# A change to a kernel

A Trainium2 kernel in raw Bass. Each change is traced through the code before it is run; then its result is given, and at the end why.

## The inputs

The reference program's inputs, by name, type and shape:

~~~text
x: float32 [2, 512, 128]
cond_1024: float32 [2, 128]
mask_Bx1x1xS_ff0: float32 [2, 1, 1, 512]
L0_cond_w_q: float32 [128, 128]
L0_cond_b_q: float32 [128]
L0_cond_w_k: float32 [128, 128]
L0_cond_b_k: float32 [128]
L0_cond_w_v: float32 [128, 128]
L0_cond_b_v: float32 [128]
L0_cond_w_o: float32 [128, 128]
L0_cond_b_o: float32 [128]
L0_cond_w_f1: float32 [128, 512]
L0_cond_b_f1: float32 [512]
L0_cond_w_f2: float32 [512, 128]
L0_cond_b_f2: float32 [128]
L0_cond_w_ada: float32 [128, 768]
L0_cond_b_ada: float32 [768]
L0_attn_qkv_w: float32 [192, 128]
L0_attn_qkv_alpha: float32 [192, 1]
L0_attn_bias_q: float32 [1, 16, 1, 1]
L0_attn_bias_k: float32 [1, 16, 1, 1]
L0_attn_q_alpha: float32 [1, 16, 1, 1]
L0_attn_q_zp: float32 [1, 16, 1, 1]
L0_attn_k_alpha: float32 [1, 16, 1, 1]
L0_attn_k_zp: float32 [1, 16, 1, 1]
L0_attn_v_alpha: float32 [1, 16, 1, 1]
L0_attn_v_zp: float32 [1, 16, 1, 1]
L0_attn_attn_alpha: float32 [1, 16, 1, 1]
L0_attn_attn_zp: float32 [1, 16, 1, 1]
L0_attn_proj_w: float32 [128, 64]
L0_attn_proj_b: float32 [128]
L0_attn_proj_alpha: float32 [128, 1]
L0_cond2_c_attn_w: float32 [128, 384]
L0_cond2_c_attn_b: float32 [384]
L0_cond2_c_proj_w: float32 [128, 128]
L0_cond2_c_proj_b: float32 [128]
L0_cond2_uk_w: float32 [128, 128]
L0_cond2_uk_b: float32 [128]
L0_cond2_uv_w: float32 [128, 128]
L0_cond2_uv_b: float32 [128]
L0_ffn_wqkv: float32 [2, 128, 1536]
L0_ffn_q_scale: float32 [2, 64]
L0_ffn_k_scale: float32 [2, 64]
L0_ffn_wo: float32 [2, 512, 128]
L0_ffn_ln_g: float32 [2, 128]
L0_ffn_ln_b: float32 [2, 128]
L0_ffn_w1: float32 [2, 128, 682]
L0_ffn_b1: float32 [2, 682]
L0_ffn_w2: float32 [2, 341, 128]
L0_ffn_b2: float32 [2, 128]
~~~

## The kernel

This version passes the check below. Parts that the changes do not touch are left out, as marked.

~~~python
from contextlib import ExitStack
import numpy as np
import concourse.bass as bass
from concourse import mybir
F32 = mybir.dt.float32
F16 = mybir.dt.float16
BF16 = mybir.dt.bfloat16
U8 = mybir.dt.uint8
U16 = mybir.dt.uint16
ALU = mybir.AluOpType
ACT = mybir.ActivationFunctionType
X = mybir.AxisListType.X
P = 128
B, S, D = 2, 512, 128
TB = S // P
T = B * TB
H = 16
HD = D // H
# ... lines 19 to 24 left out
DH, DHD, WINDOW, DEPTH = 8, 64, 64, 2
INNER = DH * DHD
HID = int(D * 4 * 2 / 3)
# ... lines 28 to 49 left out
def build(nc, d, out):
    with ExitStack() as ctx:
# ... lines 52 to 57 left out
        sem = Semaphores()
        count = {}
        def signal(ins, name, n=1):
# ... lines 61 to 63 left out
        ps = ctx.enter_context(nc.psum_tensor("ps", [P, 8, 512], F32))
# ... lines 65 to 69 left out
        next_row = cst[:, 2 * P + 256:3 * P + 256]
        next_tile = cst[:, 3 * P + 256:4 * P + 256]
        ident = cst[:, 0:P]
# ... lines 73 to 77 left out
        rope = sb("rope", [P, 4, TB, DHD])
# ... lines 79 to 84 left out
        staged = sb("staged", [P, 2, 1024], F16)
        o_tok = sb("o_tok", [P, T, D])
        small = {}
        def sm(name, n=T):
            if name not in small:
                small[name] = sb("s_" + name, [P, n])
            return small[name][:, :]
# ... lines 92 to 144 left out
        qkvD = carve([T, 3 * INNER], start=0)
        qTD = carve([INNER // P, T * P])
        kTD = carve([INNER // P, T * P])
        oTD = carve([INNER // P, T * P])
        sqD = oTD.rearrange("p a b -> p (a b)").rearrange("p (n c) -> p n c", n=TB)
        probTD = carve([2, 512])
        gateT = carve([2, 512], start=0)
        hidTD = carve([3, T * P], start=8192)
# ... lines 153 to 156 left out
        w_h1 = sb("w_h1", [P, DEPTH, 2 * HID])
        w_h2 = sb("w_h2", [P, DEPTH, 3, D])
        ropeL = sb("ropeL", [P, 4, TB, DHD])
        TURN = {n: i for i, n in enumerate(("a", "ao", "m", "b", "bo", "c", "co", "d0", "e0", "d1", "e1"))}
# ... lines 161 to 171 left out
        def twice_a(engine, b, copy):
            for i, (pad, pairs) in enumerate(((padq, ((0, 1), (2, 3))), (padk, ((0, 2), (1, 3))))):
                a = pad[:, TB * b:TB * b + TB, :].rearrange("p t (h s e) -> p t h s e", s=4, e=HD)
                for (src, dst), name in zip(pairs, ("highA", "lowA")):
                    engine.wait_ge(sem[name], 2 * b + i + 1)
                    copy(a[:, :, :, dst, :], a[:, :, :, src, :]).then_inc(sem[f"twiceA{b}"], 1)
        def keys_and_values_b(engine, b, copy):
            r = slice(TB * b, TB * b + TB)
# ... lines 180 to 182 left out
            for i in range(2):
                copy(pads[:, :, :, i, :], k).then_inc(sem[f"kvB{b}"], 1)
            copy(vB[:, r, :, 0:HQ], v).then_inc(sem[f"kvB{b}"], 1)
# ... lines 186 to 191 left out
        def again_c(engine, b, copy):
            for k, (pad, slots) in enumerate(((padqC, Q_SLOTS), (padkC, K_SLOTS))):
                a = pad[:, TB * b:TB * b + TB, :].rearrange("p t (h s) -> p t h s", h=H)
                for i in range(2):
                    engine.wait_ge(sem["partC"], 6 * b + 3 * k + i + 1)
                    first = slots[i][0]
                    for c in slots[i][1:]:
                        copy(a[:, :, :, c:c + HD], a[:, :, :, first:first + HD]).then_inc(sem[f"againC{b}"], 1)
        def place(tile):
            return {3: (0, 0), 2: (1, 0), 0: (1, 384), 1: (2, 0)}[tile]
        def at(tile):
# ... lines 203 to 213 stand in the diff
            return ps[:, 6 * (u % 2):6 * (u % 2) + 2, 0:256].rearrange("p j (a k) -> p j a k", k=P)
        def rope_terms(engine, t0, n, i, t1, t2, step):
            q = qkvD[:, t0:t0 + n, 512 * i:512 * i + 512].rearrange("p t (h c) -> p t h c", h=DH)
            def tab(k, a, w):
                return ropeL[:, k, t0 % TB:t0 % TB + n, a:a + w].unsqueeze(2).to_broadcast([P, n, DH, w])
            step(engine.tensor_tensor(t1, q, tab(2 * i, 0, 64), ALU.mult))
            step(engine.tensor_tensor(t2[:, :, :, 0:32], q[:, :, :, 32:64], tab(2 * i + 1, 0, 32), ALU.mult))
            step(engine.tensor_tensor(t2[:, :, :, 32:64], q[:, :, :, 0:32], tab(2 * i + 1, 32, 32), ALU.mult))
            return engine.tensor_tensor(q if i == 0 else t1, t1, t2, ALU.add)
        def scale_k(engine, t0, n, t1):
# ... lines 224 to 229 stand in the diff
            return a.unsqueeze(2).to_broadcast([P, a.shape[1], k])
        block = ctx.enter_context(nc.Block())
        @block.sync
        def _(sp):
# ... lines 234 to 252 left out
            load(rope[:, :, :, :], d["rope"].rearrange("k (t p) c -> p k t c", p=P), "w2_in")
            load(b1T[:, :, :], d["b1T"], "w3_in")
            for l in range(DEPTH):
                load(w_d1[:, l, :], d["wqkv"][l], "w3_in")
                load(w_do[:, l, :, :], d["wo"][l].rearrange("(c p) n -> p c n", p=P), "w3_in")
                load(w_h1[:, l, :], d["w1"][l], "w3_in")
                load(w_h2[:, l, 0:2, :], d["w2"][l, 0:2 * P].rearrange("(c p) n -> p c n", p=P), "w3_in")
                load(w_h2[0:HID - 2 * P, l, 2, :], d["w2"][l, 2 * P:HID], "w3_in")
# ... lines 261 to 265 left out
        def _(pool):
            def step(ins, name="pool_step"):
                pool.wait_ge(sem[name], signal(ins, name))
# ... lines 269 to 275 left out
            for b in range(B):
                pool.wait_ge(sem["hfA"], b + 1)
                r = slice(TB * b, TB * b + TB)
                nc.gpsimd.tensor_tensor(vA[:, r, :, 0:HD], z[:, r, 2 * D:3 * D].rearrange("p t (h e) -> p t h e", e=HD),
                                        sm("one", T * H).rearrange("p (t h) -> p t h", h=H)[:, r, :].unsqueeze(3)
                                        .to_broadcast([P, TB, H, HD]), ALU.mult).then_inc(sem["vA"], 1)
# ... lines 282 to 317 left out
            mask = maskT[:, :].unsqueeze(2).unsqueeze(3).to_broadcast([P, T, H, 1])
# ... lines 319 to 324 left out
            for b in range(B):
                pool.wait_ge(sem["qC"], b + 1)
                r = slice(TB * b, TB * b + TB)
                nc.gpsimd.tensor_tensor(zsq[:, r, D:2 * D], z[:, r, 0:D], per_tile(img[:, b, 0:D], TB), ALU.mult)\
                    .then_inc(sem["zimg"], 1)
                nc.gpsimd.tensor_copy(vC[:, r, :, 0:HD], z[:, r, 2 * D:3 * D].rearrange("p t (h e) -> p t h e", e=HD))\
# ... lines 331 to 338 stand in the diff
                if t % TB:
# ... lines 340 to 348 stand in the diff
                        if u % 2 == 0:
                            mixed_values(l, TB * b + u // 2)
                        pool.wait_ge(sem["ratesD"], U + 1)
                        rs = sm("rsD", 16)[:, 4 * (U % 4):4 * (U % 4) + 4]
                        nc.gpsimd.tensor_tensor(prob_d(U), prob_d(U), per_row(rs, P), ALU.mult).then_inc(sem["normD"], 1)
        @block.scalar
        def _(act):
# ... lines 356 to 360 left out
            def squares(src, t, out, name):
                nc.scalar.activation(wide["sq"][:, t, :], src[:, t, :], ACT.Square, accum_out=sm(out)[:, t:t + 1])\
# ... lines 363 to 392 left out
            def copy_half(p, half, rows=P):
                act.wait_ge(sem["turned"], 2 * TURN[p] + half + 1)
                nc.scalar.activation(uT[0:rows, half * 512:half * 512 + 512], ps[0:rows, 6 + half, :], ACT.Copy)\
                    .then_inc(sem["turned_copied"], 1)
            def copy_shifted(l, half):
                c = half * 512
                act.wait_ge(sem["turned"], 2 * TURN[f"d{l}"] + half + 1)
                nc.scalar.activation(uT[0:64, c:c + 512], ps[0:64, 6 + half, :], ACT.Copy)
                nc.scalar.activation(uT[64:P, c + 1:c + 512], ps[64:P, 6 + half, 0:511], ACT.Copy)\
                    .then_inc(sem["turned_copied"], 1)
# ... lines 403 to 438 left out
            for n in range(B * 4 * TB):
                for half in range(2):
# ... lines 441 to 443 left out
                    nc.scalar.activation(prob[:, n % 2, half * 1024:half * 1024 + 1024],
                                         ps[:, 2 * half:2 * half + 2, :], ACT.Exp,
                                         scale=HD ** -0.5).then_inc(sem["expA"], 1)
# ... lines 447 to 450 left out
            for half in range(2):
                for t in range(TB * half, TB * half + TB):
# ... lines 453 to 455 left out
                    nc.scalar.activation(wide["sq"][:, 4 * (t % 2):4 * (t % 2) + 4, :].rearrange("p a b -> p (a b)"),
                                         hid1[:, t, :], ACT.Square, accum_out=sm("f2")[:, t:t + 1]).then_inc(sem["f2"], 1)
                for g in range(4 * half, 4 * half + 4):
                    act.wait_ge(sem["h1_T"], g + 1)
                    nc.scalar.activation(hid1T[:, g % 4, (g // 4) * 512:(g // 4) * 512 + 512],
                                         ps[:, 6 + g % 2, :], ACT.Copy).then_inc(sem["h1_uT"], 1)
# ... lines 462 to 466 left out
            def codes_half(m):
# ... lines 468 to 470 left out
                copy_codes(lambda o, a: nc.scalar.activation(o, a, ACT.Copy), m, 0).then_inc(sem["ptcB0"], 1)
            for n in range(B * H):
                for j in range(4):
# ... lines 474 to 478 left out
                    nc.scalar.activation(prob[:, n % 2, j * 512:j * 512 + 512], ps[:, j, :], ACT.Exp,
                                         bias=sm("nmB", 8)[:, c:c + 1],
                                         accum_out=sm("sumB", 8)[:, c:c + 1]).then_inc(sem["expB"], 1)
# ... lines 482 to 489 left out
            for n in range(B * H + 1):
                b, h = divmod(n, H)
                if n < B * H:
                    for i, qt in enumerate((3, 2, 0, 1)):
# ... lines 494 to 499 left out
                        nc.scalar.activation(probC[:, n % 2, at(qt):at(qt) + w], ps[:, bank, col:col + w], ACT.Exp,
                                             bias=nmx[:, TB * b + qt, h:h + 1]).then_inc(sem["expC"], 1)
                if n >= 1:
# ... lines 503 to 510 left out
                    nc.scalar.activation(prob_t(m), ps[:, 3:5, :].rearrange("p a b -> p (a b)"), ACT.Copy).then_inc(sem["ptC_A"], 1)
                if n >= 1 and n % H == 0:
                    b = n // H - 1
                    act.wait_ge(sem["imx"], b + 1)
                    nc.scalar.activation(eimg[:, TB * b:TB * b + TB, :], simg[:, TB * b:TB * b + TB, :], ACT.Exp)\
# ... lines 516 to 518 left out
            for l in range(DEPTH):
                def squares_d(b):
                    r = slice(TB * b, TB * b + TB)
                    act.wait_ge(sem["devD"], B * l + b + 1)
                    nc.scalar.activation(sqL[:, r, :], devL[:, r, :], ACT.Square).then_inc(sem["lnsq"], 1)
                def roots_d(b):
# ... lines 525 to 534 stand in the diff
                    act.wait_ge(sem["d_mm"], T * l + t + 1)
                    k = 3 * (t % 2)
                    nc.scalar.activation(qkvD[:, t, :], ps[:, k:k + 3, :].rearrange("p a b -> p (a b)"), ACT.Copy)\
                        .then_inc(sem["d_ev"], 1)
                    if t >= TB:
                        act.wait_ge(sem["d_ss"], T * l + t - 3)
                    act.wait_ge(sem["d_ev"], T * l + t + 1)
# ... lines 542 to 583 stand in the diff
                gates(0, 0)
                gates(0, 1)
                squares_d(1)
# ... lines 587 to 592 left out
        def _(dve):
            V = nc.vector
            def step(ins, name="dve_step"):
                dve.wait_ge(sem[name], signal(ins, name))
            def free(ins, name="dve_step"):
                signal(ins, name)
# ... lines 599 to 602 left out
            def mul(o, a, b, name="dve_step"):
                step(V.tensor_tensor(o, a, b, ALU.mult), name)
            def add(o, a, b, name="dve_step"):
                step(V.tensor_tensor(o, a, b, ALU.add), name)
            def ts(o, a, s1, op1, s2=None, op2=None, name="dve_step"):
# ... lines 608 to 611 left out
            def stt(o, a, s1, b, op1, op2, name="dve_step"):
                step(V.scalar_tensor_tensor(out=o, in0=a, scalar=s1, in1=b, op0=op1, op1=op2), name)
            def total(o, a, name="dve_step"):
# ... lines 615 to 648 left out
            def modulate(p, sc, sh):
# ... lines 650 to 653 left out
                for b in range(B):
# ... lines 655 to 657 left out
                    dve.wait_ge(sem["dve_step"], count["dve_step"])
# ... lines 659 to 701 left out
            def put_o(l, t):
                dve.wait_ge(sem["pvD"], T * 2 * l + 2 * t + 2)
                free(V.tensor_copy(oTD[:, :, t * P:t * P + P], ps[:, 4 + t % 2, :].rearrange("p (a b) -> p a b", b=P)),
                     "o_D")
# ... lines 706 to 825 left out
            def scale_b(b):
                if b == 0:
                    dve.wait_ge(sem["dve_step"], count["dve_step"])
# ... lines 829 to 874 left out
            for n in range(B * H + 5):
                if n < B * H:
                    for half in range(2):
# ... lines 878 to 881 left out
                        free(V.tensor_reduce(sm("nmB", 8)[:, c:c + 2], ps[:, 2 * half:2 * half + 2, :], X, ALU.max,
                                             negate=True), "maxB")
# ... lines 884 to 956 left out
            for n in range(B * H + 4):
# ... lines 958 to 979 left out
                if 1 <= n <= B * H:
# ... lines 981 to 986 left out
                    free(V.tensor_copy(prob_v(m), ps[:, 5, 0:256]), "ptC_V")
                if n in (H + 2, B * H + 2):
                    b = n // H - 1
                    r = slice(TB * b, TB * b + TB)
                    dve.wait_ge(sem["eimg"], b + 1)
                    mul(o_tok[:, r, :].rearrange("p t (h e) -> p t h e", e=HD),
                        img[:, b, D:2 * D].rearrange("p (h e) -> p h e", e=HD).unsqueeze(1).to_broadcast([P, TB, H, HD]),
                        eimg[:, r, :].unsqueeze(3).to_broadcast([P, TB, H, HD]))
                g = (n - 6) // 4
                if n >= 6 and (n - 6) % 4 == 0:
                    dve.wait_ge(sem["pvC"], g + 1)
                    free(V.tensor_copy(oT[:, g % 2, :], ps[:, 6, :]), "oT_C")
                if n >= 7 and (n - 7) % 4 == 0:
# ... lines 1000 to 1003 left out
                    if g % 4 == 3:
# ... lines 1005 to 1008 left out
                        ob = o_tok[:, TB * b:TB * b + TB, :].rearrange("p t (h e) -> p t h e", e=HD)
                        add(ob, ob, outC[:, :, :, 0:HD])
                        mul(ob, ob, outC[:, :, :, HD].unsqueeze(3).to_broadcast([P, TB, H, HD]), "ocn")
            f, h = wide["u"], wide["x1"]
            def send(b):
                step(V.tensor_copy(h[:, TB * b:TB * b + TB, 0:64], f[:, TB * b:TB * b + TB, 0:64]), "f_mid")
# ... lines 1015 to 1021 stand in the diff
            dn, dq8 = sm("dn", 16 * T), sm("dq8", 8 * T)
            for l in range(DEPTH):
                step(V.memset(uT[64:P, 0:T * P:512], 0.0), "constants")
                for i, name in ((0, "q_scale"), (2, "k_scale")):
                    s_ = v_(name)[:, l * DHD:(l + 1) * DHD]
                    mul(ropeL[:, i], rope[:, i], per_tile(s_, TB))
                    for a in range(2):
                        mul(ropeL[:, i + 1, :, 32 * a:32 * a + 32], rope[:, i + 1, :, 32 * a:32 * a + 32],
                            per_tile(s_[:, 32 - 32 * a:64 - 32 * a], TB),
                            name="dve_step")
                def norms(t):
                    dve.wait_ge(sem["d_sq"], T * l + t + 1)
                    free(V.tensor_reduce(sm("dss", 16 * T)[:, 16 * t:16 * t + 16],
                                         sqD[:, t % TB, :].rearrange("p (n c) -> p n c", c=DHD), X, ALU.add), "d_ss")
                def factors(b):
                    dve.wait_ge(sem["d_n"], B * l + b + 1)
                    d_ = dn[:, 64 * b:64 * b + 64]
                    ts(d_, d_, 1e-12, ALU.max)
# ... lines 1040 to 1061 stand in the diff
                    ts(sm("s1")[:, r], sm("s1")[:, r], 1.0 / D, ALU.mult)
                    step(V.tensor_tensor(devL[:, r, :], h[:, r, :], per_row(sm("s1")[:, r]), ALU.subtract), "devD")
                def variance(b):
                    r = slice(TB * b, TB * b + TB)
                    dve.wait_ge(sem["lnsq"], B * l + b + 1)
                    total(sm("var")[:, r], sqL[:, r, :])
                    ts(sm("var")[:, r], sm("var")[:, r], 1.0 / D, ALU.mult, 1e-5, ALU.add, "lnvar")
                def normalise(b):
                    r = slice(TB * b, TB * b + TB)
                    dev = devL[:, r, :]
                    dve.wait_ge(sem["lnstd"], B * l + b + 1)
                    recip(sm("std")[:, r], sm("std")[:, r])
                    for t in range(TB * b, TB * b + TB):
                        free(V.scalar_tensor_tensor(out=devL[:, t, :], in0=devL[:, t, :], scalar=sm("std")[:, t:t + 1],
# ... lines 1076 to 1143 stand in the diff
                    r = slice(TB * b, TB * b + TB)
                    dve.wait_ge(sem["g_mm"], B * l + b + 1)
                    step(V.tensor_tensor(f[:, r, :], f[:, r, :], ps[:, 5 - b, :].rearrange("p (t c) -> p t c", t=TB),
                                         ALU.add), "g_ev")
                    add(f[:, r, :], f[:, r, :], per_tile(v_("b2")[:, l * D:(l + 1) * D], TB), "f_ready")
# ... lines 1149 to 1155 stand in the diff
                gated(0, 1)
                variance(1)
# ... lines 1158 to 1164 left out
        def _(pe):
            M = nc.tensor.matmul
            def transposes(p, src, rows=P, tiles=range(T)):
                for t in tiles:
                    ins = nc.tensor.transpose(ps[0:rows, 6 + t // 4, (t % 4) * P:(t % 4) * P + P], src(t), ident)
                    if t % 4 == 3:
                        ins.then_inc(sem["turned"], 1)
            def project(p, lhs, rhs, n, chunks=1):
                for t in range(T):
                    if t % 4 == 0 and p != "f":
                        pe.wait_ge(sem["turned_copied"], 2 * TURN[p] + t // 4 + 1)
                    if t >= 6:
                        pe.wait_ge(sem["taken"], projected(p, t - 6))
                    for c in range(chunks):
                        ins = M(ps[:, t % 6, 0:n], lhs(t, c), rhs(c), start=(c == 0), stop=(c == chunks - 1))
                    ins.then_inc(sem["projected"], 1)
            def keep_busy(n):
                for _ in range(n):
                    M(ps[:, 5, :], ones16[:, :], ones16[:, 0:1].to_broadcast([P, 512]), start=True, stop=True)
# ... lines 1184 to 1359 left out
            for b in range(B):
                M(ps[:, 2 + b, 0:2 * D], cond_b[:, b, :], w_img[:, :], start=True, stop=True).then_inc(sem["imgP"], 1)
# ... lines 1362 to 1424 left out
            for n in range(B * H + 4):
# ... lines 1426 to 1435 left out
                if n + 1 < B * H:
                    s_c(n + 1, slice(0, 1))
# ... lines 1438 to 1446 left out
            transposes("co", lambda t: o_tok[:, t, :])
# ... lines 1448 to 1450 left out
            for l in range(DEPTH):
                for t in range(T):
# ... lines 1453 to 1461 left out
                    if t % TB == 0:
                        pe.wait_ge(sem["turned_copied"], 2 * TURN[f"d{l}"] + t // TB + 1)
                        if l == 0:
                            pe.wait_ge(sem["taken"], projected("co", T - 1))
                    if t >= 2:
                        pe.wait_ge(sem["d_ev"], T * l + t - 1)
# ... lines 1468 to 1502 stand in the diff
                          start=True, stop=False)
                    for a in range(2):
                        for half in range(2):
                            for j in range(2):
                                r, pair = slice(64 * j, 64 * j + 64), 2 * (u % 2) + a
                                q = qTD[r, pair, t * P + WINDOW * half:t * P + WINDOW * half + WINDOW]
                                o = scores_d(u)[WINDOW * half:WINDOW * half + WINDOW, j, a, :]
                                k = kTD[r, pair, t * P:t * P + P]
                                if half == 0:
                                    if t % TB:
                                        M(o[:, WINDOW:P], q, kTD[r, pair, t * P - WINDOW:t * P], start=False, stop=False)
                                    o, k = o[:, 0:WINDOW], k[:, 0:WINDOW]
                                ins = M(o, q, k, start=False, stop=(a == 1))
                    ins.then_inc(sem["sD"], 1)
                def pv_d(t, v):
                    for half in range(2):
                        rows = slice(0, WINDOW if half == 0 and t % TB == 0 else P)
                        for a in range(2):
                            for j in range(2):
                                pair, c = 2 * (v % 2) + a, P * (2 * j + a) + WINDOW * half
                                values = 2 * INNER * half + DHD * (2 * pair + j)
                                o = P * pair + WINDOW * half
# ... lines 1525 to 1565 stand in the diff
                def hidden(b, c):
# ... lines 1567 to 1576 stand in the diff
                    pe.wait_ge(sem["hg"], 3 * (B * l + b + 1))
                    for tt in range(TB):
                        for c in range(3):
                            w = CHUNK[c]
                            ins = M(ps[:, 5 - b, tt * P:tt * P + P], hidTD[0:w, c, 512 * b + tt * P:512 * b + tt * P + P],
# ... lines 1582 to 1585 left out
                shift_rows(1)
# ... lines 1587 to 1593 left out
def rope_tables():
# ... lines 1595 to 1601 left out
    scale = (base[None, :] ** power[:, None]).astype(f)
# ... lines 1603 to 1605 left out
    return np.stack([both(cos * scale, cos * scale), both(-sin * scale, sin * scale),
# ... lines 1607 to 1650 left out
~~~

## The check

Each version is built for the chip and then run in the instruction-level simulator with its race detector on. The run must end, and the outputs must be finite and agree with the reference within bounds. A version can fail by a data race, a semaphore race, a deadlock, NaN or inf, wrong values, a read of memory that it has not written, or a refusal by the build. The simulator fills memory that was never written with NaN and refuses most reads of bytes that still belong to an earlier tile. The race detector takes semaphore waits and drains, with what follows from them, as order. Queue order serves between TensorE's matmuls and transposes, except in the row-tile case below; on another engine it does not order a compute instruction's write after an earlier compute instruction's read, whatever the distance. It also counts as data races, when nothing orders them, two engines on one PSUM bank and 32-partition quadrant, reads included; two matmuls from different row tiles of one tiling mode into one bank and quadrant; and two Pool instructions in which different Q7 cores both read or both write the same 16 partitions, the cores being counted from each operand's start partition. A wait on an engine's compute instruction covers its earlier compute instructions. Most reads of SBUF or PSUM bytes last written under another tensor's name are refused, padding included.

## Change 1, to the kernel above

~~~diff
--- before.py
+++ after.py
@@ -203,11 +203,16 @@
             bank, col = place(tile)
             return 512 * bank + col
         nmx, simg, eimg = (sm(n, T * H).rearrange("p (t h) -> p t h", h=H) for n in ("nmx", "simg", "eimg"))
-        S_BANKS = (0, 1, 6, 7)
         devL = o_tok[:, :, :]
         sqL = staged[:, :, :].bitcast(F32).rearrange("p a (b c) -> p (a b) c", c=D)
-        def evacuate_qk(copy, b, i):
-            return copy((qTD, kTD)[i // 4][:, i % 4, b * 512:b * 512 + 512], ps[:, S_BANKS[i % 4], :])
+        UNITS = 2 * T
+        PIECES = 4
+        def turned_piece(p, i):
+            return (kTD, qTD)[i // 2][:, 2 * (i % 2):2 * (i % 2) + 2, 2 * P * p:2 * P * p + 2 * P]
+        def shifted_d(b):
+            return ps[:, 7, 0:256] if b else ps[:, 1, 256:512]
+        def spare_d(s):
+            return ps[:, 6 * s:6 * s + 2, 256:512]
         def prob_d(U):
             return (wide["sq"], wide["dev"])[U // 2 % 2][:, 4 * (U % 2):4 * (U % 2) + 4, :]
         def scores_d(u):
@@ -224,6 +229,10 @@
             k = qkvD[:, t0:t0 + n, 512:1024].rearrange("p t (h c) -> p t h c", h=DH)
             factor = sm("dn", 16 * T)[:, 16 * t0:16 * t0 + 16 * n].rearrange("p (t k h) -> p t k h", t=n, k=2)[:, :, 1, :]
             return engine.tensor_tensor(k, t1, factor.unsqueeze(3).to_broadcast([P, n, DH, DHD]), ALU.mult)
+        def rotated_k(p):
+            if p == 0:
+                return kTD[:, 0, :].rearrange("p (t h c) -> p t h c", t=2, h=DH)
+            return kTD[:, 2:4, 512:1024].rearrange("p t (h c) -> p t h c", h=DH)
         def per_tile(a, n=T):
             return a.unsqueeze(1).to_broadcast([P, n, a.shape[1]])
         def per_row(a, k=D):
@@ -331,8 +340,7 @@
                     .then_inc(sem["vC"], 1)
             again_c(pool, 1, nc.gpsimd.tensor_copy)
             def mixed_values(l, t):
-                b = t // TB
-                pool.wait_ge(sem["qkT_D"], 8 * (B * l + b) + 4)
+                pool.wait_ge(sem["qkT_D"], PIECES * (T // 2 * l + t // 2 + 1))
                 if T * l + t:
                     pool.wait_ge(sem["normD"], 2 * (T * l + t))
                 step(nc.gpsimd.tensor_copy(qkvD[0:WINDOW, t, 0:INNER], qkvD[0:WINDOW, t, 2 * INNER:3 * INNER]), "mixD")
@@ -340,9 +348,9 @@
                     step(nc.gpsimd.tensor_copy(qkvD[WINDOW:P, t, 0:INNER], qkvD[WINDOW:P, t - 1, 2 * INNER:3 * INNER]), "mixD")
             for l in range(DEPTH):
                 pool.wait_ge(sem["d_dn"], B * l + 1)
-                for t in (0, 2):
-                    r1 = qTD[:, t // 2, :].rearrange("p (t h c) -> p t h c", t=2, h=DH)
-                    scale_k(nc.gpsimd, t, 2, r1).then_inc(sem["rope0"], 1)
+                for p in range(2):
+                    pool.wait_ge(sem["ropeK"], 2 * l + p + 1)
+                    scale_k(nc.gpsimd, 2 * p, 2, rotated_k(p)).then_inc(sem["keys0"], 1)
                 for b in range(B):
                     for u in range(TB * 2):
                         U = T * 2 * l + TB * 2 * b + u
@@ -525,10 +533,10 @@
                     r = slice(TB * b, TB * b + TB)
                     act.wait_ge(sem["lnvar"], B * l + b + 1)
                     nc.scalar.activation(sm("std")[:, r], sm("var")[:, r], ACT.Sqrt).then_inc(sem["lnstd"], 1)
-                def turned_qk(b):
-                    for i in range(8):
-                        act.wait_ge(sem["qkT_D"], 8 * (B * l + b) + i + 1)
-                        evacuate_qk(lambda o, a: nc.scalar.activation(o, a, ACT.Copy), b, i).then_inc(sem["qk_ev"], 1)
+                def turned_qk(p, i, s):
+                    n = PIECES * (T // 2 * l + p) + (i if p else (i + 2) % 4)
+                    act.wait_ge(sem["qkT_D"], n + 1)
+                    nc.scalar.activation(turned_piece(p, i), spare_d(s), ACT.Copy).then_inc(sem["qk_ev"], 1)
                 for t in range(T):
                     if t in (0, 2):
                         copy_shifted(l, t // 2)
@@ -542,42 +550,42 @@
                     nc.scalar.activation(sqD[:, t % TB, :], qkvD[:, t, 0:2 * INNER], ACT.Square).then_inc(sem["d_sq"], 1)
                     if t in (TB, T - 1):
                         if t == T - 1:
-                            turned_qk(0)
+                            for k, i in enumerate((2, 3, 0, 1)):
+                                turned_qk(0, i, 1 - k % 2)
                         b = t // (T - 1)
                         act.wait_ge(sem["d_ss"], T * l + TB * (b + 1))
                         nc.scalar.activation(sm("dn", 16 * T)[:, 64 * b:64 * b + 64], sm("dss", 16 * T)[:, 64 * b:64 * b + 64],
                                              ACT.Sqrt).then_inc(sem["d_n"], 1)
-                for b in range(B):
-                    for u in range(TB * 2 + 2):
-                        U = T * 2 * l + TB * 2 * b + u
-                        if u == TB * 2 and b == 0:
-                            turned_qk(1)
-                        if u < TB * 2:
-                            act.wait_ge(sem["maxD"], U + 1)
-                            if U >= 4:
-                                act.wait_ge(sem["ptD"], U - 3)
-                            for k in range(4):
-                                j, a = divmod(k, 2)
-                                c = 4 * (U % 4) + k
-                                h = 8 * (TB * b + u // 2) + 4 * (u % 2) + 2 * a + j
-                                nc.scalar.activation(prob_d(U)[:, k, :], scores_d(u)[:, j, a, :], ACT.Exp,
-                                                     scale=sm("dq8", 8 * T)[:, h:h + 1], bias=sm("nbD", 16)[:, c:c + 1],
-                                                     accum_out=sm("sumD", 16)[:, c:c + 1]).then_inc(sem["expD"], 1)
-                        if b == 1 and u == 6:
-                            squares_d(0)
-                        if u >= 2:
-                            v = u - 2
-                            act.wait_ge(sem["ptD"], U - 1)
-                            if U >= 4:
-                                act.wait_ge(sem["pvD"], U - 3)
-                            nc.scalar.activation(probTD[:, v % 2, :], ps[:, 2 + v % 2, :], ACT.Copy).then_inc(sem["ptcD"], 1)
+                for u in range(UNITS + 2):
+                    U = UNITS * l + u
+                    if u < UNITS:
+                        act.wait_ge(sem["maxD"], U + 1)
+                        if U >= 4:
+                            act.wait_ge(sem["ptD"], U - 3)
+                        for k in range(4):
+                            j, a = divmod(k, 2)
+                            c = 4 * (U % 4) + k
+                            h = 8 * (u // 2) + 4 * (u % 2) + 2 * a + j
+                            nc.scalar.activation(prob_d(U)[:, k, :], scores_d(u)[:, j, a, :], ACT.Exp,
+                                                 scale=sm("dq8", 8 * T)[:, h:h + 1], bias=sm("nbD", 16)[:, c:c + 1],
+                                                 accum_out=sm("sumD", 16)[:, c:c + 1]).then_inc(sem["expD"], 1)
+                    if u < UNITS - 4:
+                        turned_qk(u // 4 + 1, u % 4, u % 2)
+                    if u == UNITS - 1:
+                        squares_d(0)
+                    if u >= 2:
+                        v = u - 2
+                        act.wait_ge(sem["ptD"], U - 1)
+                        if U >= 4:
+                            act.wait_ge(sem["pvD"], U - 3)
+                        nc.scalar.activation(probTD[:, v % 2, :], ps[:, 2 + v % 2, :], ACT.Copy).then_inc(sem["ptcD"], 1)
                 def gates(b, c):
                     q = 3 * (B * l + b) + c
                     w = CHUNK[c]
                     act.wait_ge(sem["e_mm"], q + 1)
                     if q >= 2:
                         act.wait_ge(sem["hg"], q - 1)
-                    nc.scalar.activation(gateT[0:w, q % 2, :], ps[0:w, 2 * (c % 2), :], ACT.Gelu,
+                    nc.scalar.activation(gateT[0:w, q % 2, :], ps[0:w, 2 - 2 * (c % 2), :], ACT.Gelu,
                                          bias=b1T[0:w, l, 3 + c:4 + c]).then_inc(sem["gelu"], 1)
                 roots_d(0)
                 copy_half(f"e{l}", 0)
@@ -1015,7 +1023,7 @@
             def receive(l, b):
                 dve.wait_ge(sem["shift_mm"], B * l + b + 1)
                 step(V.tensor_copy(h[:, TB * b:TB * b + TB, 64:D],
-                                   ps[:, 7, 256 * (1 - b):256 * (1 - b) + 256].rearrange("p (t c) -> p t c", t=TB)))
+                                   shifted_d(b).rearrange("p (t c) -> p t c", t=TB)))
             for t in range(T):
                 dve.wait_ge(sem["projected"], projected("co", t))
                 taken(t, V.tensor_tensor(wide["u"][:, t, :], ps[:, t % 6, 0:D], v_("c_proj_b"), ALU.add))
@@ -1040,22 +1048,39 @@
                     recip(d_, d_)
                     ts(dq8[:, 32 * b:32 * b + 32].rearrange("p (t h) -> p t h", t=TB),
                        d_.rearrange("p (t k h) -> p t k h", t=TB, k=2)[:, :, 0, :], 8.0, ALU.mult, name="d_dn")
-                for t in range(TB):
+                work1 = o_tok[:, :, :].rearrange("p t c -> p (t c)").rearrange("p (t h c) -> p t h c", t=2, h=DH)
+                work2 = staged[:, :, :].bitcast(F32).rearrange("p a b -> p (a b)")\
+                    .rearrange("p (t h c) -> p t h c", t=2, h=DH)
+                def rotate(p, i, r1):
+                    q = qkvD[:, 2 * p:2 * p + 2, 512 * i:512 * i + 512].rearrange("p t (h c) -> p t h c", h=DH)
+                    def tab(k, a, w):
+                        t = 2 * p % TB
+                        return ropeL[:, k, t:t + 2, a:a + w].unsqueeze(2).to_broadcast([P, 2, DH, w])
+                    step(V.tensor_tensor(r1, q, tab(2 * i, 0, 64), ALU.mult))
+                    yield
+                    step(V.tensor_tensor(work2[:, :, :, 0:32], q[:, :, :, 32:64], tab(2 * i + 1, 0, 32), ALU.mult))
+                    step(V.tensor_tensor(work2[:, :, :, 32:64], q[:, :, :, 0:32], tab(2 * i + 1, 32, 32), ALU.mult))
+                    yield
+                    step(V.tensor_tensor(r1 if i else q, r1, work2, ALU.add),
+                         "ropeQ" if i == 0 else "ropeK" if p < 2 else "dve_step")
+                    yield
+                    if i and p >= 2:
+                        step(scale_k(V, 2 * p, 2, r1), "keys1")
+                        yield
+                def at_once(pieces):
+                    for _ in pieces:
+                        pass
+                norms(0)
+                dve.wait_ge(sem["d_ev"], T * l + 2)
+                at_once(rotate(0, 1, rotated_k(0)))
+                for t in range(1, TB):
                     norms(t)
-                    if t % 2:
-                        r1, r2 = (a[:, t // 2, :].rearrange("p (t h c) -> p t h c", t=2, h=DH) for a in (qTD, kTD))
-                        step(rope_terms(V, t - 1, 2, 1, r1, r2, step))
+                at_once(rotate(0, 0, work1))
                 factors(0)
-                for t in (0, 2):
-                    r1 = o_tok[:, :, :].rearrange("p t c -> p (t c)").rearrange("p (t h c) -> p t h c", t=2, h=DH)
-                    r2 = staged[:, :, :].bitcast(F32).rearrange("p a b -> p (a b)")\
-                        .rearrange("p (t h c) -> p t h c", t=2, h=DH)
-                    step(rope_terms(V, t, 2, 0, r1, r2, step), "ropeQ")
-                def add_o(b):
-                    r = slice(TB * b, TB * b + TB)
-                    dve.wait_ge(sem["do_mm"], T * l + TB * b + TB)
-                    add(f[:, r, :], f[:, r, :], ps[:, 5 - b, :].rearrange("p (t c) -> p t c", t=TB), "do_ev")
-                    send(b)
+                at_once(rotate(1, 1, rotated_k(1)))
+                def add_o(t, n, o):
+                    dve.wait_ge(sem["do_mm"], T * l + t + n)
+                    add(f[:, t:t + n, :], f[:, t:t + n, :], o.rearrange("p (t c) -> p t c", t=n), "do_ev")
                 def less_mean(b):
                     r = slice(TB * b, TB * b + TB)
                     total(sm("s1")[:, r], h[:, r, :])
@@ -1076,68 +1101,54 @@
                                                     in1=v_("ln_g")[:, l * D:(l + 1) * D], op0=ALU.mult, op1=ALU.mult))
                     dve.wait_ge(sem["dve_step"], count["dve_step"])
                     add(dev, dev, per_tile(v_("ln_b")[:, l * D:(l + 1) * D], TB), "lnD")
-                def late_rope():
-                    r1 = o_tok[:, :, :].rearrange("p t c -> p (t c)").rearrange("p (t h c) -> p t h c", t=2, h=DH)
-                    r2 = staged[:, :, :].bitcast(F32).rearrange("p a b -> p (a b)")\
-                        .rearrange("p (t h c) -> p t h c", t=2, h=DH)
-                    for t0, i in ((TB, 0), (TB, 1), (TB + 2, 0), (TB + 2, 1)):
-                        q = qkvD[:, t0:t0 + 2, 512 * i:512 * i + 512].rearrange("p t (h c) -> p t h c", h=DH)
-                        def tab(k, a, w):
-                            return ropeL[:, k, t0 % TB:t0 % TB + 2, a:a + w].unsqueeze(2).to_broadcast([P, 2, DH, w])
-                        step(V.tensor_tensor(r1, q, tab(2 * i, 0, 64), ALU.mult))
-                        yield
-                        step(V.tensor_tensor(r2[:, :, :, 0:32], q[:, :, :, 32:64], tab(2 * i + 1, 0, 32), ALU.mult))
-                        step(V.tensor_tensor(r2[:, :, :, 32:64], q[:, :, :, 0:32], tab(2 * i + 1, 32, 32), ALU.mult))
-                        yield
-                        step(V.tensor_tensor(q if i == 0 else r1, r1, r2, ALU.add), "dve_step" if i else "ropeQ")
-                        yield
-                        if i:
-                            step(scale_k(V, t0, 2, r1), "rope1")
-                            yield
                 for t in range(TB, T):
                     norms(t)
                 factors(1)
-                rest = late_rope()
-                for b in range(B):
-                    for u in range(TB * 2 + 1):
-                        U = T * 2 * l + TB * 2 * b + u
-                        if u < TB * 2:
-                            dve.wait_ge(sem["sD"], U + 1)
-                            c = 4 * (U % 4)
-                            if U >= 4:
-                                dve.wait_ge(sem["expD"], 4 * (U - 3))
-                            nm, nb = (sm(n, 16)[:, c:c + 4].rearrange("p (j a) -> p j a", j=2) for n in ("nmD", "nbD"))
-                            step(V.tensor_reduce(nm, scores_d(u), X, ALU.max, negate=True))
-                            if b == 1 and u == 5:
-                                receive(l, 0)
-                            hh = 8 * (TB * b + u // 2) + 4 * (u % 2)
-                            free(V.tensor_tensor(nb, nm, dq8[:, hh:hh + 4].rearrange("p (a j) -> p j a", j=2), ALU.mult),
-                                 "maxD")
-                        if b == 0 and u < TB * 2:
-                            next(rest, None)
-                        if u >= 1:
-                            dve.wait_ge(sem["expD"], 4 * U)
-                            c = 4 * ((U - 1) % 4)
-                            if U >= 5:
-                                dve.wait_ge(sem["normD"], U - 4)
-                            free(V.reciprocal(sm("rsD", 16)[:, c:c + 4], sm("sumD", 16)[:, c:c + 4]), "ratesD")
-                        if b == 0 and u < TB * 2:
-                            next(rest, None)
-                        if u >= 5 and u % 2:
-                            put_o(l, TB * b + (u - 5) // 2)
-                        if b == 1 and u == 2:
-                            add_o(0)
-                        if b == 1 and u == 6:
-                            less_mean(0)
-                        if b == 1 and u == 7:
-                            variance(0)
-                    put_o(l, TB * b + TB - 2)
-                    put_o(l, TB * b + TB - 1)
+                def later_rotations():
+                    yield from rotate(1, 0, work1)
+                    for p in (2, 3):
+                        yield from rotate(p, 1, work1)
+                        yield from rotate(p, 0, work1)
+                rest = later_rotations()
+                next(rest)
+                for u in range(UNITS + 1):
+                    U = UNITS * l + u
+                    if u < UNITS:
+                        dve.wait_ge(sem["sD"], U + 1)
+                        c = 4 * (U % 4)
+                        if U >= 4:
+                            dve.wait_ge(sem["expD"], 4 * (U - 3))
+                        nm, nb = (sm(n, 16)[:, c:c + 4].rearrange("p (j a) -> p j a", j=2) for n in ("nmD", "nbD"))
+                        step(V.tensor_reduce(nm, scores_d(u), X, ALU.max, negate=True))
+                        hh = 8 * (u // 2) + 4 * (u % 2)
+                        free(V.tensor_tensor(nb, nm, dq8[:, hh:hh + 4].rearrange("p (a j) -> p j a", j=2), ALU.mult),
+                             "maxD")
+                        if u == 12:
+                            add_o(0, 2, ps[:, 0, 256:512])
+                        if u == 13:
+                            add_o(2, 2, ps[:, 6, 256:512])
+                            send(0)
+                        if u == 14:
+                            receive(l, 0)
+                    next(rest, None)
+                    if u >= 1:
+                        dve.wait_ge(sem["expD"], 4 * U)
+                        c = 4 * ((U - 1) % 4)
+                        if U >= 5:
+                            dve.wait_ge(sem["normD"], U - 4)
+                        free(V.reciprocal(sm("rsD", 16)[:, c:c + 4], sm("sumD", 16)[:, c:c + 4]), "ratesD")
+                    next(rest, None)
+                    if u >= 5 and u % 2:
+                        put_o(l, (u - 5) // 2)
+                    if u == 14:
+                        less_mean(0)
+                variance(0)
+                put_o(l, T - 2)
                 def gated(b, c):
                     q = 3 * (B * l + b) + c
                     w = CHUNK[c]
                     dve.wait_ge(sem["gelu"], q + 1)
-                    free(V.scalar_tensor_tensor(out=hidTD[0:w, c, 512 * b:512 * b + 512], in0=ps[0:w, 2 * (c % 2) + 1, :],
+                    free(V.scalar_tensor_tensor(out=hidTD[0:w, c, 512 * b:512 * b + 512], in0=ps[0:w, 3 - 2 * (c % 2), :],
                                                 scalar=b1T[0:w, l, c:c + 1], in1=gateT[0:w, q % 2, :],
                                                 op0=ALU.add, op1=ALU.mult), "hg")
                 def finish(b):
@@ -1149,7 +1160,9 @@
                     if l + 1 == DEPTH:
                         add(wide["dev"][:, r, :], f[:, r, :], x[:, r, :], "result")
                 normalise(0)
-                add_o(1)
+                put_o(l, T - 1)
+                add_o(TB, TB, ps[:, 0, :])
+                send(1)
                 gated(0, 0)
                 receive(l, 1)
                 less_mean(1)
@@ -1468,35 +1481,31 @@
                     for i in range(3):
                         ins = M(ps[:, 3 * (t % 2) + i, :], tile_T(t), w_d1[:, l, 512 * i:512 * i + 512], start=True, stop=True)
                     ins.then_inc(sem["d_mm"], 1)
-                def turn_qk(b):
-                    pe.wait_ge(sem[f"rope{b}"], 2 * (l + 1))
-                    pe.wait_ge(sem["ropeQ"], 4 * l + 2 * (b + 1))
-                    if b == 0:
-                        pe.wait_ge(sem["d_ev"], T * (l + 1))
-                        pe.wait_ge(sem["turned_copied"], 2 * TURN[f"d{l}"] + 2)
-                    for i in range(8):
-                        if i >= 4:
-                            pe.wait_ge(sem["qk_ev"], 8 * (B * l + b) + i - 3)
-                        for tt in range(TB):
-                            c = 512 * (i // 4) + P * (i % 4)
-                            ins = nc.tensor.transpose(ps[:, S_BANKS[i % 4], tt * P:(tt + 1) * P],
-                                                      qkvD[:, TB * b + tt, c:c + P], ident)
-                        ins.then_inc(sem["qkT_D"], 1)
-                def project_o(t):
-                    pe.wait_ge(sem["o_D"], T * l + TB * (t // TB) + TB)
+                def turn_piece(p, i, s):
+                    if i < 2:
+                        pe.wait_ge(sem[f"keys{p // 2}"], 2 * l + p % 2 + 1)
+                    else:
+                        pe.wait_ge(sem["ropeQ"], T // 2 * l + p + 1)
+                    for k in range(2):
+                        for tt in range(2):
+                            c = 512 * (1 - i // 2) + P * (2 * (i % 2) + k)
+                            ins = nc.tensor.transpose(spare_d(s)[:, k, P * tt:P * tt + P], qkvD[:, 2 * p + tt, c:c + P], ident)
+                    ins.then_inc(sem["qkT_D"], 1)
+                def project_o(t, o):
+                    pe.wait_ge(sem["o_D"], T * l + t + 1)
                     for c in range(4):
-                        ins = M(ps[:, 5 - t // TB, (t % TB) * P:(t % TB) * P + P], oTD[:, c, t * P:(t + 1) * P],
+                        ins = M(o, oTD[:, c, t * P:(t + 1) * P],
                                 w_do[:, l, c, :], start=(c == 0), stop=(c == 3))
                     ins.then_inc(sem["do_mm"], 1)
                 def shift_rows(b):
                     pe.wait_ge(sem["f_mid"], B * l + b + 1)
-                    c, t0 = 256 * (1 - b), TB * b
+                    t0 = TB * b
                     f = wide["u"]
-                    M(ps[:, 7, c:c + 256], next_row, f[:, t0:t0 + TB, 64:D], start=True, stop=False)
-                    M(ps[:, 7, c + 64:c + 256], next_tile, f[:, t0:t0 + TB - 1, 64:D], start=False, stop=True)\
+                    M(shifted_d(b), next_row, f[:, t0:t0 + TB, 64:D], start=True, stop=False)
+                    M(shifted_d(b)[:, 64:256], next_tile, f[:, t0:t0 + TB - 1, 64:D], start=False, stop=True)\
                         .then_inc(sem["shift_mm"], 1)
-                def s_d(b, u):
-                    t = TB * b + u // 2
+                def s_d(u):
+                    t = u // 2
                     m = P * (u % (2 * TB) < 2)
                     for j in range(2):
                         M(ps[:, 6 * (u % 2) + j, 0:256], identb[:, :], dmask[:, m:m + P].unsqueeze(1).to_broadcast([P, 2, P]),
@@ -1525,41 +1534,54 @@
                                 ins = M(ps[64 * j:64 * j + 64, 4 + t % 2, o:o + WINDOW], qkvD[rows, t, values:values + DHD],
                                         probTD[rows, v % 2, c:c + WINDOW], start=True, stop=True)
                     ins.then_inc(sem["pvD"], 1)
-                turn_qk(0)
-                for b in range(B):
-                    pe.wait_ge(sem["qk_ev"], 8 * (B * l + b + 1))
-                    for u in range(TB * 2 + 3):
-                        U = T * 2 * l + TB * 2 * b + u
-                        if u == TB * 2 and b == 0:
-                            pe.wait_ge(sem["expD"], 4 * U)
-                            turn_qk(1)
-                        if u < TB * 2:
-                            if u >= 2:
-                                pe.wait_ge(sem["expD"], 4 * (U - 1))
-                            if b == 1 and u == 5:
-                                shift_rows(0)
-                            s_d(b, u)
-                        if b == 1 and u < TB // 2:
-                            project_o(2 * u)
-                            project_o(2 * u + 1)
-                        if 2 <= u < TB * 2 + 2:
-                            pe.wait_ge(sem["normD"], U - 1)
-                            if U >= 4:
-                                pe.wait_ge(sem["ptcD"], U - 3)
-                            for k in range(4):
-                                ins = nc.tensor.transpose(ps[:, 2 + u % 2, P * k:P * k + P], prob_d(U - 2)[:, k, :], ident)
-                            ins.then_inc(sem["ptD"], 1)
-                        if u >= 3:
-                            t = TB * b + (u - 3) // 2
-                            pe.wait_ge(sem["ptcD"], U - 2)
-                            pe.wait_ge(sem["mixD"], 2 * (T * l + t) - (B * l + b) + 1)
-                            if u % 2 and T * l + t >= 2:
-                                pe.wait_ge(sem["o_D"], T * l + t - 1)
-                            if u % 2 and t == TB + 1:
-                                pe.wait_ge(sem["do_ev"], B * l + 1)
-                            pv_d(t, u - 3)
-                for t in range(TB, T):
-                    project_o(t)
+                pe.wait_ge(sem["turned_copied"], 2 * TURN[f"d{l}"] + 2)
+                for k, i in enumerate((2, 3, 0, 1)):
+                    if k == 1:
+                        pe.wait_ge(sem["d_ev"], T * l + T - 1)
+                    if k >= 2:
+                        pe.wait_ge(sem["qk_ev"], UNITS * l + k - 1)
+                    turn_piece(0, i, 1 - k % 2)
+                pe.wait_ge(sem["d_ev"], T * (l + 1))
+                for u in range(UNITS + 3):
+                    U = UNITS * l + u
+                    if u < UNITS:
+                        if u >= 2:
+                            pe.wait_ge(sem["expD"], 4 * (U - 1))
+                            pe.wait_ge(sem["qk_ev"], UNITS * l + min(u + 3, UNITS))
+                        if u % 4 == 0:
+                            pe.wait_ge(sem["qk_ev"], UNITS * l + u + 4)
+                        if u < UNITS - 4:
+                            turn_piece(u // 4 + 1, u % 4, u % 2)
+                        if u in (12, 13):
+                            for k in range(2):
+                                project_o(2 * (u - 12) + k, ps[:, 6 * (u % 2), 256 + P * k:256 + P * k + P])
+                        if u >= 14:
+                            pe.wait_ge(sem["do_ev"], 3 * l + u - 13)
+                        if u == 14:
+                            shift_rows(0)
+                        s_d(u)
+                    if 2 <= u < UNITS + 2:
+                        pe.wait_ge(sem["normD"], U - 1)
+                        if U >= 4:
+                            pe.wait_ge(sem["ptcD"], U - 3)
+                        for k in range(4):
+                            ins = nc.tensor.transpose(ps[:, 2 + u % 2, P * k:P * k + P], prob_d(U - 2)[:, k, :], ident)
+                        ins.then_inc(sem["ptD"], 1)
+                    if u >= 3:
+                        t = (u - 3) // 2
+                        b = t // TB
+                        pe.wait_ge(sem["ptcD"], U - 2)
+                        pe.wait_ge(sem["mixD"], 2 * (T * l + t) - (B * l + b) + 1)
+                        if u % 2 and T * l + t >= 2:
+                            pe.wait_ge(sem["o_D"], T * l + t - 1)
+                        pv_d(t, u - 3)
+                    if u >= UNITS:
+                        if u == UNITS:
+                            pe.wait_ge(sem["expD"], 4 * (U - 1))
+                            pe.wait_ge(sem["lnsq"], B * l + 1)
+                        t = TB + u - UNITS
+                        project_o(t, ps[:, 0, P * (t - TB):P * (t - TB) + P])
+                project_o(T - 1, ps[:, 0, 3 * P:4 * P])
                 def turn_e(b):
                     pe.wait_ge(sem["lnD"], B * l + b + 1)
                     transposes(f"e{l}", lambda t: devL[:, t, :], tiles=range(TB * b, TB * b + TB))
@@ -1567,10 +1589,12 @@
                     q = 3 * (B * l + b) + c
                     w = CHUNK[c]
                     pe.wait_ge(sem["turned_copied"], 2 * TURN[f"e{l}"] + b + 1)
+                    if c == 1:
+                        pe.wait_ge(sem["do_ev"], 3 * (l + 1))
                     if q >= 2:
                         pe.wait_ge(sem["hg"], q - 1)
                     for a in (1, 0):
-                        ins = M(ps[0:w, 2 * (c % 2) + 1 - a, :], w_h1[:, l, HID * a + P * c:HID * a + P * c + w],
+                        ins = M(ps[0:w, 3 - 2 * (c % 2) - a, :], w_h1[:, l, HID * a + P * c:HID * a + P * c + w],
                                 uT[:, 512 * b:512 * b + 512], start=True, stop=True)
                     ins.then_inc(sem["e_mm"], 1)
                 def down(b):
~~~

### Trace

1. Hunks in order (T=8, TB=4, UNITS=16, PIECES=4).
- Helpers: `turned_piece` (into kTD/qTD), `shifted_d` (bank 7 or bank 1), `spare_d(s)` (banks 6s and 6s+1, columns 256:512). `S_BANKS` is removed.
- `rotated_k`: scratch in `kTD[:,0,:]` (p=0) and `kTD[:,2:4,512:1024]` (p=1).
- Pool: new `qkT_D` count; `scale_k` waits on `ropeK` and increments `keys0`.
- ACT: `turned_qk` per piece; one unit loop; the gate bank becomes `2-2*(c%2)`.
- DVE: `receive` reads `shifted_d`; `rotate`, `add_o(t,n,o)`; one unit loop; `gated` bank `3-2*(c%2)`; reordered tail.
- PE: `turn_piece`, `project_o(t,o)`, `shift_rows`, one unit loop; new banks and a `do_ev` wait in `hidden`.

2. Semaphore names. `ropeK`, `keys0` and `keys1` are new. `Semaphores` and `signal` are left out, so their allocation is not judged.

3. Counts per layer.
- `qkT_D` and `qk_ev`: 4+12=16.
- `ropeK`, `keys0`, `keys1`: 2 each.
- `ropeQ`: 4, in order p=0..3.
- `do_ev`: 3. `do_mm`: 8, in order t=0..7.

All the waits' multipliers (`UNITS*l`, `2*l`, `T//2*l`, `3*l`) agree with these.

4. Prologue, l=0. PE turns pieces 2,3,0,1 with s=1,0,1,0.
- `d_mm` tile t uses banks 0-2 (even t) or 3-5 (odd t).
- k=0 writes banks 6,7 after `turned_copied`, which covers `copy_shifted`.
- k=1 writes banks 0,1 after `d_ev>=7`, which is tile 6's evacuation.
- k=2 waits `qk_ev>=1` (banks 6,7); k=3 waits `>=2` (banks 0,1).
- ACT waits n+1 with n=(i+2)%4, giving 1,2,3,4 in the same order.

Deadlock? k=0 needs `ropeQ>=1`, which follows `norms(3)`. k=2 needs `keys0>=1`, which needs `d_dn>=1` from `factors(0)`, which needs ACT's Sqrt at t=4. All of this comes before ACT's t=7 wait, so no cycle forms.

5. Does a turned piece overwrite live key scratch? Piece (0,0) writes `kTD[:,0:2,0:256]`, over `rotated_k(0)`. Its transpose waited `keys0>=1`, so Pool's read is finished. `rotated_k(1)` occupies chunks 2:4, columns 512:1024. Those bytes are first rewritten by pieces (2,1) and (3,1). PE waited `keys0>=2` earlier, at piece (1,0), so Pool's read is ordered. Pieces (0,1) and (1,1) stay below column 512. At l=1 DVE writes the scratch after `d_sq`, which follows `d_mm`. That in turn follows all layer-0 score matmuls on PE. This holds.

6. Does `d_ev` cover the tiles that `rotate` reads? `rotate(0,1)` follows `d_ev>=2`. Later rotations follow `norms(3)` or `norms(7)`, and each `d_sq` follows ACT's own `d_ev` wait. `rotate(0,0)` overwrites q in place after `norms(1..3)`, so ACT's Square reads are done. Pool's write of k follows `d_dn`, which is later than those Squares.

7. Spare and score columns share banks. At unit u, PE writes `spare_d(u%2)` and then `scores_d(u)`, both in banks 6(u%2) and 6(u%2)+1.
- Readers at u: DVE's max, ACT's exps, ACT's `turned_qk`.
- The exps wait on `maxD`, which is after `sD`, which follows the transposes on PE. The copy follows the exps on ACT. So PE is finished and DVE's read is done.
- Reuse at u+2: `expD>=4(U-1)` covers unit u. ACT's copy at unit w is increment w+5, so unit u-2 needs u+3, exactly `min(u+3,16)`.
- u=0 waits `>=4`, covering prologue pieces k=2 and k=3. u=1 inherits that wait.
- u=12 waits 15 and then 16.

The score matmul's start flag clears bits only. The Trainium skill, "PSUM — Partial Sum Buffer", states that unwritten bytes of the region keep their data, so the transposed columns survive.

8. Are q and k ready for `s_d(u)`? It needs pair u//4. At u=4 the wait is `qk_ev>=8`, i.e. pieces of units 0..3. ACT makes piece 3 after exp 3, which needs no unit-4 PE work. This holds at u=8 (12) and u=12 (16).

9. Generator pacing and deadlock. Yields run 3, then 4, 3, 4, 3, for 17 in all. One is taken before the loop and two per unit, so unit u takes calls 2u+2 and 2u+3.
- `ropeQ`=2 at call 3 (u=0). PE needs it at u=2.
- `keys1`=1 at call 7 (u=2), needed at u=4.
- `ropeQ`=3 at call 10 (u=4), needed at u=6.
- `keys1`=2 at call 14 (u=6), needed at u=8.
- `ropeQ`=4 at call 17 (u=7), needed at u=10.

Every increment is early enough. `work1` and `work2` are free from u=8, before `less_mean(0)` at u=14.

10. Pool. `mixed_values(t)` overwrites the q columns of tile t after `qkT_D>=4(t//2+1)`, which covers that pair's q transposes. For t=2 (Pool u=4) it needs 8, produced at PE u=3. PE u=3 needs only `normD>=2`. PE's `mixD` wait for t=2 comes at u=7. No cycle.

11. `project_o` and `add_o` in the score banks.
- u=12: PE writes `ps[:,0,256:512]` after `qk_ev>=16`. It needs `o_D>=2`, from `put_o(1)` at DVE u=7.
- u=13: it needs `o_D>=4`, from `put_o(3)` at DVE u=11. That waits `pvD>=8`, which PE issues at u=10.
- DVE reads bank 0 in `add_o(0,2,...)` right after `free(..., "maxD")` for u=12.
- ACT at u=12 waits only `maxD>=U+1` and `ptD`, then reads `scores_d(12)`, which is `ps[:,0:2,0:256]`. Exps k=0,1 (j=0) read bank 0.

Does anything order DVE's `add` against those exps? `add_o` waits only `do_mm>=t+n`=2, which PE raised before `s_d(12)`. DVE's `expD` wait at this point is 4(U-3)=36, i.e. unit 8; the earlier `4*U` wait at u=11 gave 44, i.e. unit 10. The wait covering unit 12 (`expD>=52`) comes in the second half of u=13. ACT never waits on `do_ev`. So both engines are released by the same `maxD` increment and read bank 0 on all 128 partitions. The Trainium skill, "PSUM — Partial Sum Buffer", states that a ScalarE read with a VectorE read on one bank and quadrant collides, even at disjoint columns. The check counts this as a data race.

12. The same pattern repeats twice.
- u=13: `add_o(2,2,ps[:,6,256:512])` runs against the exps of `scores_d(13)` in bank 6.
- u=14: `receive(l,0)` reads `ps[:,1,256:512]` after `maxD`, against exps k=2,3 in bank 1. The removed code placed `receive` before the `maxD` increment, where `step` ordered it ahead of ACT. That order is gone.

13. Remaining places.
- PE u=14 waits `do_ev>=1` and u=15 waits `>=2` before rewriting banks 0 and 6.
- `shift_rows(0)` into bank 1 follows `expD>=4(U-1)`.
- Tail, u=16: `expD>=60` covers unit 14. `lnsq>=1` follows `devD`, hence `receive`. `project_o(4..6)` need `put_o` at DVE u=13, u=15 and after `variance(0)`. t=7 needs `put_o(T-1)` after `normalise(0)`, which depends only on ACT's `roots_d(0)`.
- `hidden` c=0 uses banks 2,3; c=1 uses banks 0,1 after `do_ev>=3`. The PE call order of the tail is left out.
- `sqL` and `devL` replace the work areas under the same tensor names.
- Operands are legal: each DVE op has one PSUM input, and Pool touches only SBUF. No new space is allocated.

14. Weighing. The counts agree, no cycle appears through unit 12, and the scratch reuse is ordered. The first unordered pair is at l=0, u=12: DVE's `add_o` read and ACT's Exp reads of bank 0. No wait orders them in either direction, so it stands on every schedule, and u=13 and u=14 repeat it. The forecast is a data race, as a PSUM bank conflict.

Verdict before the run: it fails with a data race (chance of passing: 6 in 100).

### Result

The version failed with a data race.

~~~text
PsumBankConflict: PSUM bank conflict (core 0): Activation READ(ps) and the earlier DVE READ(ps) both use PSUM bank 0, partitions 0-31, and nothing orders them: the earlier instruction is DVE instruction #918 and engine Activation is only synchronized with DVE instructions through #917.
Prior Instruction I-4179 : DVE TensorTensor wait:S[do_mm]>=2 out=[dt.float32@u_set:[[1024, 128], [1, 256]]] in=[dt.float32@u_set:[[1024, 128], [1, 256]], dt.float32@ps_set+256:[[4096, 128], [1, 256]]] op=AluOpType.add  update:S[do_ev]++1
Current Instruction I-1881 : ACT Activation wait:S[ptD]>=9 out=[dt.float32@sq_set:[[1024, 128], [1, 128]], dt.float32@s_sumD_set:[[16, 128], [1, 1]]] in=[dt.float32@ps_set:[[4096, 128], [1, 128]], dt.float32@s_nbD_set:[[16, 128], [1, 1]], dt.float32@s_dq8_set+48:[[64, 128], [1, 1]], 0] func=ActivationFunctionType.Exp  update:S[expD]++1
~~~

## Trying a fix

Step 11 found it: DVE #918 is the `add_o` read of bank 0 after `do_mm>=2`, while the Activation Exp is ordered only through #917, the `maxD` instruction. Step 12 repeats it twice. All three reads must precede their unit's `maxD` increment.

~~~diff
--- before.py
+++ after.py
@@ -1121,7 +1121,4 @@
                         nm, nb = (sm(n, 16)[:, c:c + 4].rearrange("p (j a) -> p j a", j=2) for n in ("nmD", "nbD"))
                         step(V.tensor_reduce(nm, scores_d(u), X, ALU.max, negate=True))
-                        hh = 8 * (u // 2) + 4 * (u % 2)
-                        free(V.tensor_tensor(nb, nm, dq8[:, hh:hh + 4].rearrange("p (a j) -> p j a", j=2), ALU.mult),
-                             "maxD")
                         if u == 12:
                             add_o(0, 2, ps[:, 0, 256:512])
@@ -1131,4 +1128,7 @@
                         if u == 14:
                             receive(l, 0)
+                        hh = 8 * (u // 2) + 4 * (u % 2)
+                        free(V.tensor_tensor(nb, nm, dq8[:, hh:hh + 4].rearrange("p (a j) -> p j a", j=2), ALU.mult),
+                             "maxD")
                     next(rest, None)
                     if u >= 1:
~~~

Each moved read follows `sD`, for which PE already waited on the exps of two units before, and completes before `maxD` releases the new exps. PE raises the needed `do_mm` and `shift_mm` before that same `sD`, so no cycle arises, and no count changes. The remaining risk is a second conflict in the tail, where the order of PE's calls is left out. Chance of passing: 82 in 100.

The patched version passed the check.

The pass confirms that completing the three reads before `maxD` clears bank 0 and uncovers no second fault; the moves at `u == 13` and `u == 14` were not tested alone, and the patched version was not run on a chip. The patch cures the fault with real ordering. The plan's "All three reads must precede their unit's `maxD` increment" is stricter than the rule: a read that first waited on `expD` for its unit's exps of the shared bank would be ordered too. It gives up the overlap of these reads with their unit's exps. `send(0)` reads only SBUF and could have stayed after `maxD`, so that part is more order than the fault needs.

## Why change 1 failed

The rule comes from the check, and the Trainium skill, "PSUM — Partial Sum Buffer", agrees: two engines on one bank and quadrant collide, reads at disjoint columns included. On a chip, overlapping reads would end with status 1004 and wrong data read (not run). Before the change `add_o` read `ps[:, 5 - b, :]`, outside the score banks, and `receive(l, 0)` stood before `maxD`.

The trace in hindsight. The forecast was right, and step 11 decided it. The repeats of step 12 follow from the code, but the run did not report them.

Step 10, "PE u=3 needs only `normD>=2`", is false. That unit also waits `expD>=8`, `qk_ev>=6`, `ropeQ>=2`, `ptcD>=1` and `mixD>=1`, and its piece is issued before the `normD>=2` wait. The no-cycle conclusion stands.

Step 11, "both engines are released by the same `maxD` increment", is false. DVE never waits on `maxD`; the add waits `do_mm>=2`.

Steps 2 and 13 met left-out lines. The patched version's simulator pass settles the new semaphore names and the tail order.

To carry over. When a change packs a second result into the spare columns of a PSUM bank that another engine reads, check where each new read stands relative to the increment that releases that engine. A read issued after the increment is not covered by the wait, even at disjoint columns. In the same 32-partition quadrant it must complete before the increment, or waits and drains must otherwise order it before or after the other engine's accesses to that bank.
